# A change to a kernel

A Trainium2 kernel in raw Bass. Each change is traced through the code before it is run; then its result is given, and at the end why.

## The inputs

From the reference program:

~~~python
kernel_name = 'mk_decoder_preln_d1_seqx_r4_6592c0'
~~~

The reference program's inputs, by name, type and shape:

~~~text
x: float32 [32, 100, 256]
ctx_1024: float32 [32, 361, 256]
mask_Bx1x1xS2_if1: int32 [32, 1, 1, 361]
L0_attn_wq: float32 [1024, 256]
L0_attn_wk: float32 [1024, 256]
L0_attn_wv: float32 [1024, 256]
L0_attn_wo: float32 [256, 1024]
L0_xattn_Wq: float32 [256, 256]
L0_xattn_bq: float32 [256]
L0_xattn_Wk: float32 [256, 256]
L0_xattn_bk: float32 [256]
L0_xattn_Wv: float32 [256, 256]
L0_xattn_bv: float32 [256]
L0_xattn_Wo: float32 [256, 256]
L0_xattn_bo: float32 [256]
L0_ffn_centroids: float32 [8, 256]
L0_ffn_w1: float32 [8, 256, 1024]
L0_ffn_b1: float32 [8, 1024]
L0_ffn_w2: float32 [8, 1024, 256]
L0_ffn_b2: float32 [8, 256]
L0_ffn_gamma: float32 [8, 256]
L0_ffn_beta: float32 [8, 256]
~~~

## The kernel

This version passes the check below. Parts that the changes do not touch are left out, as marked.

~~~python
import math
from contextlib import ExitStack
import concourse.bass as bass
from concourse import mybir
F32 = mybir.dt.float32
F32R = mybir.dt.float32r
I32 = mybir.dt.int32
U32 = mybir.dt.uint32
ALU = mybir.AluOpType
ACT = mybir.ActivationFunctionType
AX_X = mybir.AxisListType.X
B, S, D = 32, 100, 256
KD = D // 128
# ... lines 14 to 18 left out
QT_TOK = QUAD * S
GH = 4
GB = H1 // GH
GQ = QUAD * GB
ROWS = S * O1 // HD1
NT = O1 // 128
# ... lines 25 to 29 left out
HG = 8
NEG = -1.0e30
E, F = 8, 1024
NF = F // 128
UNIT = 128
T = 2 * UNIT
# ... lines 36 to 43 stand in the diff
ROWW = D + 1
NO_TOKEN = 100000.0
def split3(pe, out, hi_l, lo_l, hi_r, lo_r, first, last):
    pe.matmul(out, hi_l, lo_r, start=first, stop=False)
    pe.matmul(out, lo_l, hi_r, start=False, stop=False)
    return pe.matmul(out, hi_l, hi_r, start=False, stop=last)
def constants(nc, c):
    with nc.semaphore("pool_step") as pool_step, nc.Block() as block:
        @block.gpsimd
        def _(pool):
# ... lines 54 to 62 left out
            pool.affine_select(out=c.ident[:], in_=c.ident[:], compare_op=ALU.not_equal, fill=1.0, base=0,
                               pattern=[[-1, 128]], channel_multiplier=1).then_inc(pool_step, 1)
            pool.affine_select(out=c.neg_ident[:], in_=c.neg_ident[:], compare_op=ALU.not_equal, fill=-1.0, base=0,
                               pattern=[[-1, 128]], channel_multiplier=1).then_inc(pool_step, 1)
            pool.affine_select(out=c.before[:], in_=c.before[:], compare_op=ALU.is_gt, fill=0.0, base=0,
                               pattern=[[1, S]], channel_multiplier=-1).then_inc(pool_step, 1)
            pool.affine_select(out=c.head_of_8[:], in_=c.head_of_8[:], compare_op=ALU.is_ge, fill=0.0, base=0,
                               pattern=[[-HD2, HG]], channel_multiplier=1).then_inc(pool_step, 1)
            pool.wait_ge(pool_step, 12)
            pool.affine_select(out=c.head_of_8[:], in_=c.head_of_8[:], compare_op=ALU.is_ge, fill=0.0, base=HD2 - 1,
                               pattern=[[HD2, HG]], channel_multiplier=-1).then_inc(pool_step, 1)
# ... lines 74 to 76 left out
        def _(dve):
# ... lines 78 to 89 left out
def stage_for_cross_attention(c, ctx, nc):
    at = [0]
# ... lines 92 to 103 left out
    at[0] = 2 * KD * O1 - 4 * (S // GB) * NT
# ... lines 105 to 112 left out
def self_attention(nc, c, x, wqkT, wvT, woT, v_dram, xs, cross):
    with ExitStack() as ctx:
        def sb(name, shape, dt=F32):
            return ctx.enter_context(nc.sbuf_tensor(name, shape, dt))
        def psum(name, shape, dt=F32):
            return ctx.enter_context(nc.psum_tensor(name, shape, dt))
        def sem(name):
            return ctx.enter_context(nc.semaphore(name))
# ... lines 121 to 157 left out
        PIECES = [(qk, half) for half in range(2) for qk in range(2)]
# ... lines 159 to 192 left out
        FQ, FV = KD, KD + 2 * NT
        FILLS = FV + 2 * QUAD
        EARLY = FQ + 10
# ... lines 196 to 202 left out
        def pair_keys(copy, r, a):
            rows = slice(64 * a, 64 * a + 64)
            out = k_pair[rows, r % 2, 0:GH * 2 * S].rearrange("p (h g j) -> p h g j", h=GH, g=2)[:, :, a, :]
            src = k_t[rows, r // GB, GH * S * (r % GB):GH * S * (r % GB + 1)]
# ... lines 207 to 222 left out
        def spread(copy, f, a):
            t, dst = (f - FQ) // 2, (q_t if (f - FQ) % 2 == 0 else k_t)
            src = bank(f)[64 * a:64 * a + 64, 0:QT_TOK].rearrange("p (i s) -> p i s", s=S)
# ... lines 226 to 229 left out
        def turned_part(r, a, odd):
            src = ps_ot[64 * a:64 * a + 64, 0:4 * S].rearrange("p (g w k two) -> p g w k two", g=2, w=2, two=2)
            dst = o_part[64 * odd:64 * odd + 64, r % 2].rearrange("p g (w a k) -> p g w a k", w=2, a=2)
# ... lines 233 to 237 left out
        def _(sp):
# ... lines 239 to 242 left out
            for n, (qk, half) in enumerate(PIECES):
                first = O1 * qk + O1 // 2 * half
# ... lines 245 to 302 left out
        def _(act):
# ... lines 304 to 375 left out
        def _(pool):
# ... lines 377 to 384 left out
            def split_weights(n):
                pool.wait_ge(piece_loaded[n], 32)
                for half in range(2):
                    hi, lo, src = columns(w_hi, n + 2, half), columns(w_lo, n + 2, half), columns(w_stage, n, half)
# ... lines 389 to 407 left out
            def split_outputs(q, r):
                s0 = SQ * (r % GB)
                hi, lo = (t[:, :, :, s0:s0 + SQ] for t in (o_hi, o_lo))
                src = o_part[:, r % 2].rearrange("p g (s t) -> p g t s", t=NT)
# ... lines 412 to 438 left out
        def _(dve):
# ... lines 440 to 446 left out
            def low_bits(n):
                dve.wait_ge(w_hi_ready, n + 1)
                hi, lo, src = (columns(t, *PIECES[n]) for t in (w_hi, w_lo, w_stage))
# ... lines 450 to 545 left out
        def _(pe):
# ... lines 547 to 682 left out
def row(b):
    return b if isinstance(b, int) else bass.ds(b, 1)
def cross_attention(nc, c, ctxT, wo, bo, kb_dram, kd, qd, ones_dram, centT, xs, moe):
    with ExitStack() as ctx:
        def sb(name, shape, dt=F32):
            return ctx.enter_context(nc.sbuf_tensor(name, shape, dt))
        def psum(name, shape, dt=F32):
            return ctx.enter_context(nc.psum_tensor(name, shape, dt))
        def sem(name):
            return ctx.enter_context(nc.semaphore(name))
# ... lines 693 to 720 left out
        o_t = sb("o_t2", [128, KD * S])
        cent = sb("cent", [128, KD, E])
        before_r = sb("before_r", [S, S], F32R)
# ... lines 724 to 732 stand in the diff
        r_rstd = sb("r_rstd", [S, 1])
        row_in = sb("row_in", [S, D])
        row_out = sb("row_out", [S, 2, ROWW])
        feats = sb("feats3", [S, D])
        f_t = sb("f_t3", [128, KD * S])
        found = sb("found", [S, 2, 2, E])
# ... lines 739 to 741 left out
        counts = sb("counts", [S, 2, E], F32R)
        place = sb("place", [S, 2, E])
        place_4 = sb("place_4", [S, 4])
        place_2 = sb("place_2", [S, 2])
        slot_f = sb("slot_f", [S, 1])
# ... lines 747 to 767 stand in the diff
        ps_o = psum("psb_o", [128, 512])
        ps_f = psum("psb_f", [128, 512])
        act_passed = c.act_passed
# ... lines 771 to 818 left out
        tables_ready = sem("tables_ready")
# ... lines 820 to 827 left out
        r_copied = sem("r_copied")
        choice = sem("choice")
        onehot_ready = sem("onehot_ready")
        counts_ready = sem("counts_ready")
# ... lines 832 to 838 stand in the diff
        FILLS = 10
        PACKS = 5
        def chosen(b):
            if not isinstance(b, int):
# ... lines 843 to 850 left out
        def exists(b, f):
            if f == RT:
                return not isinstance(b, int) or 3 <= b < B + 5
            return not isinstance(b, int) or 0 <= fill_of(b, f) < B
        def bank(p, f):
            return ps_p[(FILLS * p + f) % 2]
        def emptied(eng, b, f):
            n = fill_of(b, f)
            if f == RT:
                eng.wait_ge(r_copied, n + 1)
# ... lines 861 to 884 left out
        def _(sp):
            def ones(n):
                return ones_dram.rearrange("r n -> (r n)")[0:n].rearrange("(o n) -> o n", o=1)
            def context(b, p):
                reach(sp, c_lo_ready, b - 1)
                src = ctxT[row(b)].rearrange("o (k p) s -> p (o k) s", p=128) if not isinstance(b, int) else (
# ... lines 891 to 918 left out
            def pack(b, p, half):
# ... lines 920 to 930 left out
                for at, src in ((0, keys), (64, keys[0:32])):
                    sp.dma_start(k2[at:at + src.shape[0], p, us].rearrange("p u g n -> p (u g n)").bitcast(F32),
                                 src).then_inc(ready, 16)
# ... lines 934 to 950 left out
            for dst, src in ((c.gam, moe["gamma"]), (c.bet, moe["beta"]), (c.b1_sb, moe["b1"])):
                sp.dma_start(dst[:], src).then_inc(c.tables, 16)
            for dst, src in ((c.cen, moe["centroids"]), (c.b2_sb, moe["b2"])):
# ... lines 954 to 964 stand in the diff
            pool.memset(c_lo[:, :, :, S2:S2E].bitcast(F32), 0.0).then_inc(pad_ready, 1)
            def split_context(b, p):
# ... lines 967 to 972 left out
                pool.tensor_tensor(c_lo[:, p, :, 0:S2], c_t[p], c_hi[:, p, :, 0:S2].bitcast(F32),
                                   ALU.subtract).then_inc(c_lo_ready, 1)
            def inverse_root(b):
                pool.wait_ge(mv_ready, b + 1)
                pool.sem_inc(pool_passed, 1)
                pool.tensor_scalar(var_eps[:], mv[:, 1:2], EPS, None, ALU.add).then_inc(eps_added, 1)
                pool.wait_ge(eps_added, b + 1)
                pool.tensor_tensor(rstd[:], var_eps[:], c.minus_half[0:S, 0:1], ALU.pow).then_inc(rstd_ready, 1)
            def add_output_bias(b):
# ... lines 982 to 986 left out
                pool.tensor_tensor(xb, xb, bo_sb, ALU.add).then_inc(bo_added, 1)
# ... lines 988 to 1008 left out
            def add_counts(n, p):
                pool.wait_ge(onehot_ready, n + 1)
                reach(pool, counts_ready, n)
                pool.tensor_tensor(counts[:, 1 - p], counts[:, p].bitcast(F32), onehot[:, p].bitcast(F32),
                                   ALU.add).then_inc(counts_ready, 1)
            def send_rows(n, p):
                pool.wait_ge(r_copied, n + 3)
                reach(pool, routed[p], (n - p) * 8)
                pool.sem_inc(pool_passed, 1)
                pool.tensor_copy(row_out[:, p], at_batch(c.x, n, slice(0, ROWW))).then_inc(row_copied, 1)
                pool.tensor_tensor(place[:, 0], found[:, 1 - p, 1], region[:], ALU.add).then_inc(placing, 1)
                pool.wait_ge(placing, n * 5 + 1)
                pool.tensor_tensor(place[:, 1], place[:, 0], onehot[:, p].bitcast(F32), ALU.mult).then_inc(placing, 1)
                pool.wait_ge(placing, n * 5 + 2)
                pool.tensor_tensor(place_4[:], place[:, 1, 0:4], place[:, 1, 4:8], ALU.add).then_inc(placing, 1)
                pool.wait_ge(placing, n * 5 + 3)
                pool.tensor_tensor(place_2[:], place_4[:, 0:2], place_4[:, 2:4], ALU.add).then_inc(placing, 1)
                pool.wait_ge(placing, n * 5 + 4)
                pool.tensor_tensor(slot_f[:], place_2[:, 0:1], place_2[:, 1:2], ALU.add).then_inc(placing, 1)
# ... lines 1028 to 1032 left out
                if isinstance(n, int) and n == 0:
                    pool.wait_ge(c.xs_cleared, 16 * (QUADS - 1))
                pool.sem_inc(pool_passed, 1)
                pool.indirect_dma_start(out=xs, out_offset=bass.IndirectOffsetOnAxis(ap=slot[:, p:p + 1], axis=0),
# ... lines 1037 to 1042 stand in the diff
                    in_=c.x[:, n, :], in_offset=None).then_inc(routed[n % 2], 16)
            def routing(b, p):
                if not isinstance(b, int) or 0 <= b - 2 < B:
                    normalised_features(b - 2)
                _, found_now, placed_now = chosen(b)
                if found_now is not None:
                    add_counts(found_now, p)
                if placed_now is not None:
                    send_rows(placed_now, 1 - p)
# ... lines 1052 to 1061 left out
            pool.iota(c.x[:, :, D:ROWW].rearrange("s b o -> s (b o)"), pattern=[[S, B]], base=0, channel_multiplier=1,
                      allow_small_or_imprecise_dtypes=True).then_inc(tables_ready, 1)
            pool.iota(first_w[:], pattern=[[-1, E]], base=E, channel_multiplier=0,
                      allow_small_or_imprecise_dtypes=True).then_inc(tables_ready, 1)
            pool.memset(nan_w[:, 0:1], 0.5).then_inc(tables_ready, 1)
            pool.memset(nan_w[:, 1:E], 0.0).then_inc(tables_ready, 1)
# ... lines 1068 to 1083 stand in the diff
                if more(b, 1):
                    live(b + 1, 1 - p)
                    add_output_bias(b + 1)
# ... lines 1087 to 1098 left out
            for p in range(2):
                pool.wait_ge(routed[p], 16 * (B // 2))
        @block.scalar
        def _(act):
            act.wait_ge(w_loaded, 16 * 6)
            act.copy(wk_hi[:], wk_st).then_inc(w_hi_ready, 1)
            act.copy(wv_hi[:], wv_st).then_inc(w_hi_ready, 1)
            def x_turned(b, pp):
                act.wait_ge(xt_filled, b + 1)
                reach(act, q_filled, b)
                act.copy(x_t[:], bank(pp, XT)[:, 0:KD * S]).then_inc(xt_copied, 1)
# ... lines 1110 to 1129 left out
            def maxima(b, p, half):
# ... lines 1131 to 1136 left out
                act.dma_start(q2[97:98, p, 2 * half:2 * half + 2].rearrange("p u g (a s) -> p (u g a) s", a=2).bitcast(F32),
                              neg_max[:, half].unsqueeze(1).bitcast(F32)).then_inc(max_placed[half], 16)
# ... lines 1139 to 1146 left out
            def raw_out(b):
                act.wait_ge(pv_ready, b * 4 + 4)
                reach(act, raw_turned, b)
                act.copy(o_raw[:], ps_o[:, 0:4 * S]).then_inc(raw_copied, 1)
# ... lines 1151 to 1157 left out
            def routing(b, p):
                turned_now, found_now, placed_now = chosen(b)
                src = bank(p, RT)
# ... lines 1161 to 1167 stand in the diff
                ins.then_inc(r_copied, 1)
            keys(0, 0, 0)
            x_turned(0, 1)
# ... lines 1171 to 1225 left out
        def _(dve):
# ... lines 1227 to 1283 left out
            def choose(n, p, part):
                if part > 0:
                    dve.wait_ge(choice, n * 4 + part)
                if part == 0:
                    dve.wait_ge(r_copied, n + 2)
                    dve.reduce_max(top[:, 0:1], found[:, p, 0], AX_X).then_inc(choice, 1)
                elif part == 1:
                    dve.scalar_tensor_tensor(out=best[:, 0], in0=found[:, p, 0], scalar=top[:, 0:1], in1=first_w[:],
                                             op0=ALU.is_ge, op1=ALU.mult).then_inc(choice, 1)
                elif part == 2:
                    dve.tensor_tensor(best[:, 1], best[:, 0], nan_w[:], ALU.add).then_inc(choice, 1)
                elif part == 3:
                    dve.reduce_max(top[:, 1:2], best[:, 1], AX_X).then_inc(choice, 1)
# ... lines 1297 to 1301 left out
            def last_features(n):
                dve.wait_ge(r_rstd_ready, n + 1)
                dve.wait_ge(r_filled, n)
                dve.tensor_scalar(feats[:], c.x[:, n, 0:D], r_mv[:, 0:1], r_rstd[:], ALU.subtract,
                                  ALU.mult).then_inc(feats_ready, 1)
            def last_places(n):
                k, done = n - (B - LAST), 3 * (n - (B - LAST))
                dve.wait_ge(r_copied, n + 3)
                dve.tensor_tensor(place[:, 0], found[:, 1 - n % 2, 1], region[:], ALU.add).then_inc(last_placing, 1)
                dve.wait_ge(last_placing, done + 1)
                dve.tensor_tensor(place[:, 1], place[:, 0], onehot[:, n % 2].bitcast(F32), ALU.mult
                                  ).then_inc(last_placing, 1)
                dve.wait_ge(last_placing, done + 2)
# ... lines 1315 to 1376 stand in the diff
            keys(0, 0, 0)
            normalize(0)
# ... lines 1379 to 1389 left out
            dve.wait_ge(tables_ready, 8)
            def step(b, p):
                first = isinstance(b, int) and b == 0
# ... lines 1393 to 1419 left out
                if not (isinstance(b, int) and b < 2):
                    route_stats(b - 2)
                _, found_now, _ = chosen(b)
                for part in range(4):
                    if nxt:
                        maxima(b + 1, 1 - p, 10 + part, 11 + part)
                    if found_now is not None:
                        choose(found_now, p, part)
                    if part == 1 and not (isinstance(b, int) and b < 2):
                        route_moments(b - 2)
                if not first:
# ... lines 1431 to 1433 left out
                if found_now is not None:
                    choose(found_now, p, 4)
# ... lines 1436 to 1441 stand in the diff
                choose(B - 4, 0, part)
            quotients(B - 1)
# ... lines 1444 to 1449 left out
            for n in range(B - 3, B):
                for part in range(5):
# ... lines 1452 to 1458 stand in the diff
            pe.wait_ge(w_lo_ready, 1)
            pe.wait_ge(pad_ready, 2)
# ... lines 1461 to 1548 left out
            def routing(b, p):
                turned_now, found_now, placed_now = chosen(b)
# ... lines 1551 to 1557 left out
                if found_now is not None:
                    if isinstance(b, int) and b == 4:
                        pe.wait_ge(cent_loaded, 16)
                    pe.wait_ge(r_copied, found_now + 1)
# ... lines 1562 to 1564 left out
                if placed_now is not None:
                    pe.wait_ge(onehot_ready, placed_now + 1)
                    if isinstance(b, int) and b == 5:
                        pe.wait_ge(tables_ready, 8)
                    else:
# ... lines 1570 to 1575 stand in the diff
                ins.then_inc(r_filled, 1)
            keys(-2, 0, 0)
            turn_x(-3, 1)
# ... lines 1579 to 1595 left out
            def step(b, p):
                first = isinstance(b, int) and b == 0
# ... lines 1598 to 1667 left out
def over_batches(eng, emit):
    for b in range(6):
        emit(b, b % 2)
    with eng.Fori(3, B // 2 - 2) as i:
        emit(i * 2, 0)
# ... lines 1673 to 1678 stand in the diff
    c.w1_sb = sb("w1_sb", [128, 2, KD, F])
    c.w2_sb = sb("w2_sb", [128, 2, NF, D])
    c.gam = sb("gam", [128, KD, E])
# ... lines 1682 to 1685 left out
    c.tables = ctx.enter_context(nc.semaphore("tables4"))
    c.w_loaded = [ctx.enter_context(nc.semaphore(f"w4_loaded{n}")) for n in range(3)]
def place_of(j):
    same = sum(h == HALVES[j] for h in HALVES[:j])
    return same if HALVES[j] == 2 else BIG + same
def halves_until(j, step=1):
    return sum(HALVES[j % step:max(j, 0):step])
def expert_of(eng, c, j):
    at = place_of(j)
    return eng.value_load(c.tile_expert[0:1, at:at + 1], min_val=0, max_val=E - 1)
def load_rows(sp, c, j, xs):
    at, nh = place_of(j), HALVES[j]
    n = sp.value_load(c.tile_row[0:1, at:at + 1], min_val=0, max_val=E * MAXT * 2 // nh)
    src = xs.rearrange("(n t r) d -> n r t d", t=nh, r=UNIT)[bass.ds(n, 1)].rearrange("o r t d -> r (o t) d")
    sp.dma_start(c.rows[:, j % 3, 0:nh], src).then_inc(c.rows_loaded[j % 3], 16)
def load_weights(sp, c, j, w1_dst, w2_dst, w1, w2):
    e = expert_of(sp, c, j)
    sp.dma_start(w1_dst, w1[bass.ds(e, 1)].rearrange("o (k p) n -> p (o k) n", p=128)).then_inc(c.w_loaded[j % 3], 16)
    sp.dma_start(w2_dst, w2[bass.ds(e, 1)].rearrange("o (k p) n -> p (o k) n", p=128)).then_inc(c.w_loaded[j % 3], 16)
def experts(nc, c, xs, w1, w2, out):
    with ExitStack() as ctx:
        def sb(name, shape, dt=F32):
            return ctx.enter_context(nc.sbuf_tensor(name, shape, dt))
        def psum(name, shape, dt=F32):
            return ctx.enter_context(nc.psum_tensor(name, shape, dt))
        def sem(name):
            return ctx.enter_context(nc.semaphore(name))
        HID_ACT, HID_DVE = (0, 2, 4, 6, 7), (1, 3, 5)
        rows = c.rows
        w1_sb = [c.w1_sb[:, 0], c.w1_sb[:, 1], sb("w1_third", [128, KD, F])[:]]
        w2_sb = [c.w2_sb[:, 0], c.w2_sb[:, 1], sb("w2_third", [128, NF, D])[:]]
# ... lines 1717 to 1722 left out
        prod = sb("prod", [128, 2, D])
# ... lines 1724 to 1752 left out
        y_ready = sem("y4_ready")
        res_ready = sem("res_ready")
        scattered = c.scattered
# ... lines 1756 to 1764 stand in the diff
                reach(sp, y_filled, halves_until(j))
                load_weights(sp, c, j + 2, w1_sb[(j + 2) % 3], w2_sb[(j + 2) % 3], w1, w2)
        @block.gpsimd
        def _(pool):
            def roots(j):
                nh = HALVES[j]
                pool.wait_ge(moment_steps, 2 * halves_until(j + 1))
                pool.sem_inc(pool_passed, 1)
                pool.tensor_scalar(var_eps[:, 0, 0:nh], mv[:, 0:nh, 1], 1.0 + EPS, EPS * EPS, ALU.mult, ALU.add
                                   ).then_inc(root_steps, 1)
                pool.tensor_scalar(var_eps[:, 1, 0:nh], mv[:, 0:nh, 1], EPS, None, ALU.add).then_inc(root_steps, 1)
# ... lines 1776 to 1806 left out
        def _(act):
            act.wait_ge(c.tables, 16 * 5)
            def prepare(j):
                nh, e = HALVES[j], expert_of(act, c, j)
                act.wait_ge(turned, j + 1)
                act.sem_inc(act_passed, 1)
                for k in range(KD):
                    ins = act.activation(h_in[:, j % 2, k, 0:UNIT * nh], ps_x[:, T * k:T * k + UNIT * nh], ACT.Identity,
# ... lines 1815 to 1819 left out
            for j in range(TILES):
                nh, e = HALVES[j], expert_of(act, c, j)
                for f in HID_ACT:
                    act.wait_ge(hid_filled, NF * j + (f + 1))
                    if f == 0:
                        reach(act, y_filled, halves_until(j))
# ... lines 1826 to 1831 stand in the diff
        def _(dve):
            dve.wait_ge(c.tables, 16 * 5)
            def moments(j):
                dve.wait_ge(rows_loaded[j % 3], 16 * (j // 3 + 1))
                for t in range(HALVES[j]):
# ... lines 1837 to 1839 left out
                for t in range(HALVES[j]):
                    dve.bn_aggr(mv[:, t], stats[:, t]).then_inc(moment_steps, 1)
            def normalize(j):
                dve.wait_ge(root_steps, 3 * j + 3)
                reach(dve, turned, j)
                for t in range(HALVES[j]):
                    ins = dve.tensor_scalar(xhat[:, t], rows[:, j % 3, t, 0:D], mv[:, t, 0:1], rstd[:, 0, t:t + 1],
                                            ALU.subtract, ALU.mult)
# ... lines 1848 to 1853 left out
            def weigh(j):
# ... lines 1855 to 1857 left out
                dve.tensor_tensor(prod[:, 0:nh], feats[:, 0:nh], c.cen[:, bass.ds(e, 1), :].to_broadcast([128, nh, D]),
                                  ALU.mult).then_inc(weight_steps, 1)
                dve.wait_ge(weight_steps, 4 * j + 1)
                reach(dve, ez_ready, j)
                dve.tensor_reduce(z[:, 0:nh], prod[:, 0:nh], AX_X, ALU.add).then_inc(z_ready, 1)
# ... lines 1863 to 1865 left out
                dve.tensor_scalar(ez[:, 0:nh], ez[:, 0:nh], 1.0, None, ALU.add).then_inc(weight_steps, 1)
# ... lines 1867 to 1872 left out
            for j in range(TILES):
                nh, e = HALVES[j], expert_of(dve, c, j)
                for f in HID_DVE:
# ... lines 1876 to 1878 left out
                    dve.tensor_scalar(hid[:, f, 0:UNIT * nh], ps_h[f % 4][:, 0:UNIT * nh], c.b1_sb[:, f, bass.ds(e, 1)],
                                      0.0, ALU.add, ALU.max).then_inc(hid_dve, 1)
                    if f == 1 and j + 1 < TILES:
                        moments(j + 1)
# ... lines 1883 to 1888 stand in the diff
                reach(dve, scattered[j % 4], 16 * halves_until(j, 4))
                for t in range(nh):
                    n = halves_until(j) + t
                    dve.wait_ge(y_filled, n + 1)
                    dve.tensor_tensor(y[:, t], ps_y[n % 3][:, 0:D], c.b2_sb[:, bass.ds(e, 1), :].rearrange(
                        "p o d -> p (o d)"), ALU.add).then_inc(y_ready, 1)
                for t in range(nh):
                    dve.wait_ge(y_ready, halves_until(j) + t + 1)
                    dve.scalar_tensor_tensor(out=res[:, j % 4, t], in0=y[:, t], scalar=alpha[:, j % 2, t:t + 1],
                                             in1=xf[:, j % 2, t], op0=ALU.mult, op1=ALU.add).then_inc(res_ready, 1)
        @block.tensor
        def _(pe):
# ... lines 1901 to 1938 left out
def build(nc, ins, out):
    c = Shared()
    with ExitStack() as ctx:
        def sb(name, shape, dt=F32):
            return ctx.enter_context(nc.sbuf_tensor(name, shape, dt))
# ... lines 1944 to 1947 left out
        c.ones_r = sb("ones_r", [128, 128], F32R)
        c.before = sb("before", [S, S])
# ... lines 1950 to 1953 left out
        xs = nc.dram_tensor("routed_rows", (SLOTS, ROWW), F32, kind="Internal").ap()
        c.tile_expert = sb("tile_expert", [1, TILES], I32)
        c.tile_row = sb("tile_row", [1, TILES], I32)
        c.tiles_ready = ctx.enter_context(nc.semaphore("tiles_ready"))
        c.empty = sb("empty", [128, ROWW])
        c.xs_cleared = ctx.enter_context(nc.semaphore("xs_cleared"))
        c.scattered = [ctx.enter_context(nc.semaphore(f"scattered{p}")) for p in range(4)]
        c.act_passed = ctx.enter_context(nc.semaphore("act_passed"))
        c.dve_passed = ctx.enter_context(nc.semaphore("dve_passed"))
        c.pool_passed = ctx.enter_context(nc.semaphore("pool_passed"))
        constants(nc, c)
        kb_dram = nc.dram_tensor("key_bias_rows", (B, S2E), F32, kind="Internal").ap()
        kd = nc.dram_tensor("packed_keys", (2, 2, 128, KD * S2E), F32, kind="Internal").ap()
        qd = nc.dram_tensor("packed_queries", (2, 2, 128, KD, 2 * S), F32, kind="Internal").ap()
        ones_dram = nc.dram_tensor("ones_rows", (128, 128), F32, kind="Internal").ap()
        c.stage = sb("stage", [128, 2 * KD * O1])
        c.cross = {}
        stage_for_cross_attention(c, ctx, nc)
        cross = {"ctxT": ins["contextT"], "mask": ins["mask"], "maskT": ins["maskT"], "wq": ins["wq2T"],
                 "wk": ins["wk2T"], "wv": ins["wv2T"], "bq": ins["bq"], "bk": ins["bk"], "bv": ins["bv"], "qd": qd, "kb": kb_dram, "ones": ones_dram}
        self_attention(nc, c, ins["x"], ins["wqkT"], ins["wvT"], ins["woT"], v_dram, xs, cross)
# ... lines 1975 to 1980 stand in the diff
def kernel(**inputs):
    import numpy as _np
# ... lines 1983 to 1986 left out
    lay = {
        "x": a["x"],
        "wqkT": _np.concatenate([a["L0_attn_wq"].T, a["L0_attn_wk"].T], axis=1),
        "wvT": a["L0_attn_wv"].T,
        "woT": a["L0_attn_wo"].T,
        "contextT": a["ctx_1024"].transpose(0, 2, 1),
        "mask": a["mask_Bx1x1xS2_if1"].reshape(B, S2),
        "maskT": a["mask_Bx1x1xS2_if1"].reshape(B, S2).T,
        "wq2T": a["L0_xattn_Wq"].T.reshape(D, 2, 4, 2, 16).transpose(0, 1, 3, 4, 2).reshape(D, D),
# ... lines 1996 to 2012 left out
    arrays, ins = {}, {}
# ... lines 2014 to 2016 left out
        ins[name] = nc.dram_tensor(f"in_{name}", v.shape, _mybir.dt.from_np(v.dtype), kind="ExternalInput").ap()
# ... lines 2018 to 2021 left out
~~~

## The check

Each version is built for the chip and then run in the instruction-level simulator with its race detector on. The run must end, and the outputs must be finite and agree with the reference within bounds. A version can fail by a data race, a semaphore race, a deadlock, NaN or inf, wrong values, a read of memory that it has not written, or a refusal by the build. The simulator fills memory that was never written with NaN and refuses most reads of bytes that still belong to an earlier tile.

## Change 1, to the kernel above

~~~diff
--- before.py
+++ after.py
@@ -36,8 +36,9 @@
 BIG = B * S // T
 SMALL = (B * S + E * (UNIT - 1)) // UNIT - 2 * BIG
 TILES = BIG + SMALL
-PATTERN = (2, 2, 1, 2, 1)
-HALVES = PATTERN * (TILES // len(PATTERN))
+HALVES = (2, 2, 2, 1) + (2, 2, 1) * 2 + (2, 1) * 5
+EARLY_BATCHES = B - 6
+EARLY = -(-(S * EARLY_BATCHES - E * (T - 1)) // T)
 MAXT = (B * S + T - 1) // T
 REGION = MAXT * T
 SLOTS = E * REGION + T
@@ -724,9 +725,6 @@
         first_w = sb("first_w", [S, E])
         nan_w = sb("nan_w", [S, E])
         region = sb("region", [S, E])
-        steps = sb("steps", [1, 2, MAXT])
-        upto = sb("upto", [1, E, E])
-        tile_no = sb("tile_no", [1, TILES])
         r_stats = sb("r_stats", [S, 6])
         r_mv = sb("r_mv", [S, 2])
         r_var = sb("r_var", [S, 1])
@@ -747,21 +745,6 @@
         slot = sb("slot", [S, 2], U32)
         last_f = sb("last_f", [S, 1])
         last_slots = sb("last_slots", [S, LAST], U32)
-        free = [0]
-        def after_weights(*shape):
-            n = math.prod(shape)
-            free[0] += n
-            row = c.stage[0:1, free[0] - n:free[0]]
-            return row if len(shape) == 1 else row.rearrange("o (m n) -> o m n", n=shape[1])
-        full = after_weights(E, MAXT)
-        both = after_weights(E, E)
-        pairs, pair_end, wholes, capped, taken, units, alone, alone_end, shift = (after_weights(E) for _ in range(9))
-        past = after_weights(BIG, E)
-        past_n = after_weights(BIG, E)
-        expert_f = after_weights(BIG)
-        expert_c = after_weights(BIG)
-        first_f = after_weights(BIG)
-        row_f = after_weights(BIG)
         ps_p = [psum(f"psb_p{i}", [128, 512]) for i in range(2)]
         ps_s = [psum(f"psb_s{i}", [128, 512]) for i in range(2)]
         ps_t = [psum(f"psb_t{i}", [128, 512]) for i in range(2)]
@@ -832,7 +815,6 @@
         placing = sem("placing")
         slot_ready = sem("slot_ready")
         routed = [sem(f"routed{p}") for p in range(2)]
-        table = sem("table")
         last_placing = sem("last_placing")
         K0, Q0, K1, MT1, RT, V0, MT0, V1, V2, XT = range(10)
         KEYS = (K0, K1)
@@ -954,11 +936,14 @@
                 sp.dma_start(dst[:], src.rearrange("(o e) d -> o e d", o=1).to_broadcast([128, E, D])
                              ).then_inc(c.tables, 16)
             sp.wait_ge(c.tiles_ready, 2)
+            for p in range(2):
+                sp.wait_ge(routed[p], 16 * (EARLY_BATCHES // 2))
+            load_rows(sp, c, 0, xs)
             load_weights(sp, c, 0, c.w1_sb[:, 0], c.w2_sb[:, 0], moe["w1"], moe["w2"])
+            load_rows(sp, c, 1, xs)
+            load_weights(sp, c, 1, c.w1_sb[:, 1], c.w2_sb[:, 1], moe["w1"], moe["w2"])
             for p in range(2):
                 sp.wait_ge(routed[p], 16 * (B // 2))
-            load_rows(sp, c, 0, xs)
-            load_weights(sp, c, 1, c.w1_sb[:, 1], c.w2_sb[:, 1], moe["w1"], moe["w2"])
         @block.gpsimd
         def _(pool):
             pool.memset(c_hi[:, :, :, S2:S2E].bitcast(F32), 0.0).then_inc(pad_ready, 1)
@@ -1037,6 +1022,8 @@
                                         in_=row_out[:, p], in_offset=None).then_inc(routed[p], 16)
             def send_last_rows(n):
                 pool.wait_ge(slot_ready, n + 1)
+                if n < EARLY_BATCHES + 2:
+                    pool.wait_ge(routed[n % 2], 16 * (EARLY_BATCHES // 2))
                 pool.indirect_dma_start(
                     out=xs, out_offset=bass.IndirectOffsetOnAxis(ap=last_slots[:, n - (B - LAST):n - (B - LAST) + 1],
                                                                  axis=0),
@@ -1068,16 +1055,16 @@
             pool.memset(counts[:, 0].bitcast(F32), 0.0).then_inc(tables_ready, 1)
             pool.iota(region[:], pattern=[[REGION, E]], base=0, channel_multiplier=0,
                       allow_small_or_imprecise_dtypes=True).then_inc(tables_ready, 1)
-            pool.iota(steps[:], pattern=[[-UNIT, 2], [T, MAXT]], base=UNIT, channel_multiplier=0,
+            for kind, first in enumerate((UNIT, 0, T - 1)):
+                pool.iota(c.steps[:, kind], pattern=[[T, MAXT]], base=first, channel_multiplier=0,
+                          allow_small_or_imprecise_dtypes=True).then_inc(tables_ready, 1)
+            pool.iota(c.tile_no[:], pattern=[[1, BIG]], base=0, channel_multiplier=0,
                       allow_small_or_imprecise_dtypes=True).then_inc(tables_ready, 1)
-            for first, n in ((0, BIG), (BIG, SMALL)):
-                pool.iota(tile_no[:, first:first + n], pattern=[[1, n]], base=0, channel_multiplier=0,
-                          allow_small_or_imprecise_dtypes=True).then_inc(tables_ready, 1)
-            pool.iota(upto[:], pattern=[[1, E], [-1, E]], base=0, channel_multiplier=0,
+            pool.iota(c.upto[:], pattern=[[1, E], [-1, E]], base=0, channel_multiplier=0,
                       allow_small_or_imprecise_dtypes=True).then_inc(tables_ready, 1)
-            pool.wait_ge(tables_ready, 10)
-            pool.tensor_scalar(upto[:], upto[:], 0.0, None, ALU.is_ge).then_inc(tables_ready, 1)
             pool.wait_ge(tables_ready, 11)
+            pool.tensor_scalar(c.upto[:], c.upto[:], 0.0, None, ALU.is_ge).then_inc(tables_ready, 1)
+            pool.wait_ge(tables_ready, 12)
             def step(b, p):
                 if more(b, 3):
                     inverse_root(b + 3)
@@ -1161,7 +1148,11 @@
                 act.wait_ge(r_filled, fill_of(b, RT) + 1)
                 if turned_now is not None:
                     ins = act.copy(f_t[:], src[:, 2 * E:2 * E + KD * S])
-                parts = slice(0 if found_now is not None or b == B + 4 else 1, 2 if placed_now is not None else 1)
+                parts = slice(0 if found_now is not None else 1, 2 if placed_now is not None else 1)
+                if isinstance(b, int) and placed_now == EARLY_BATCHES:
+                    act.copy(c.totals[:, 0], src[0:1, 2 * E + KD * S:3 * E + KD * S])
+                if isinstance(b, int) and b == B + 4:
+                    act.copy(c.totals[:, 1], src[0:1, 0:E])
                 if parts.start < parts.stop:
                     ins = act.copy(found[:, p, parts], src[0:S, E * parts.start:E * parts.stop].rearrange(
                         "p (n e) -> p n e", e=E))
@@ -1315,62 +1306,6 @@
                 dve.tensor_reduce(last_f[:], place[:, 1], AX_X, ALU.add).then_inc(last_placing, 1)
                 dve.wait_ge(last_placing, done + 3)
                 dve.tensor_copy(last_slots[:, k:k + 1], last_f[:]).then_inc(slot_ready, 1)
-            def tiles():
-                n = [0]
-                def link(ins):
-                    n[0] += 1
-                    ins.then_inc(table, 1)
-                    dve.wait_ge(table, n[0])
-                dve.wait_ge(r_copied, B + 2)
-                total = found[0:1, (B + 4) % 2, 0]
-                def count(dst, kind):
-                    link(dve.tensor_tensor(full, total.unsqueeze(2).to_broadcast([1, E, MAXT]),
-                                           steps[:, kind].unsqueeze(1).to_broadcast([1, E, MAXT]), ALU.is_gt))
-                    link(dve.tensor_reduce(dst, full, AX_X, ALU.add))
-                def running(dst, src):
-                    link(dve.tensor_tensor(both, upto[:], src.unsqueeze(1).to_broadcast([1, E, E]), ALU.mult))
-                    link(dve.tensor_reduce(dst, both, AX_X, ALU.add))
-                def experts_of(at, n, end):
-                    link(dve.tensor_tensor(past[:, 0:n], end.unsqueeze(1).to_broadcast([1, n, E]),
-                                           tile_no[:, at:at + n].unsqueeze(2).to_broadcast([1, n, E]), ALU.is_le))
-                    link(dve.tensor_reduce(expert_f[:, 0:n], past[:, 0:n], AX_X, ALU.add))
-                    link(dve.tensor_scalar(expert_c[:, 0:n], expert_f[:, 0:n], float(E - 1), None, ALU.min))
-                    dve.tensor_copy(c.tile_expert[:, at:at + n], expert_c[:, 0:n]).then_inc(c.tiles_ready, 1)
-                def past_sum(n, of):
-                    link(dve.tensor_tensor(past_n[:, 0:n], past[:, 0:n], of.unsqueeze(1).to_broadcast([1, n, E]),
-                                           ALU.mult))
-                    link(dve.tensor_reduce(first_f[:, 0:n], past_n[:, 0:n], AX_X, ALU.add))
-                count(pairs, 0)
-                running(pair_end, pairs)
-                experts_of(0, BIG, pair_end)
-                past_sum(BIG, pairs)
-                link(dve.scalar_tensor_tensor(out=row_f, in0=expert_f, scalar=float(MAXT), in1=first_f,
-                                              op0=ALU.mult, op1=ALU.subtract))
-                link(dve.tensor_tensor(row_f, row_f, tile_no[:, 0:BIG], ALU.add))
-                link(dve.tensor_scalar(row_f, row_f, float(E * MAXT), None, ALU.min))
-                dve.tensor_copy(c.tile_row[:, 0:BIG], row_f).then_inc(c.tiles_ready, 1)
-                count(wholes, 1)
-                link(dve.tensor_scalar(capped, pair_end, float(BIG), None, ALU.min))
-                dve.tensor_copy(taken[:, 0:1], capped[:, 0:1])
-                link(dve.tensor_tensor(taken[:, 1:E], capped[:, 1:E], capped[:, 0:E - 1], ALU.subtract))
-                link(dve.tensor_tensor(units, wholes, pairs, ALU.add))
-                link(dve.scalar_tensor_tensor(out=alone, in0=taken, scalar=-2.0, in1=units, op0=ALU.mult, op1=ALU.add))
-                running(alone_end, alone)
-                experts_of(BIG, SMALL, alone_end)
-                link(dve.scalar_tensor_tensor(out=shift, in0=taken, scalar=-2.0, in1=alone, op0=ALU.mult,
-                                              op1=ALU.subtract))
-                link(dve.scalar_tensor_tensor(out=shift[:, 0:E - 1], in0=taken[:, 1:E], scalar=2.0,
-                                              in1=shift[:, 0:E - 1], op0=ALU.mult, op1=ALU.add))
-                past_sum(SMALL, shift)
-                row = row_f[:, 0:SMALL]
-                dve.wait_ge(c.tiles_ready, 2)
-                link(dve.scalar_tensor_tensor(out=row, in0=expert_f[:, 0:SMALL], scalar=float(2 * MAXT),
-                                              in1=first_f[:, 0:SMALL], op0=ALU.mult, op1=ALU.add))
-                link(dve.tensor_tensor(row, row, tile_no[:, BIG:TILES], ALU.add))
-                link(dve.scalar_tensor_tensor(out=row, in0=taken[:, 0:1].to_broadcast([1, SMALL]), scalar=2.0, in1=row,
-                                              op0=ALU.mult, op1=ALU.add))
-                link(dve.tensor_scalar(row, row, float(2 * E * MAXT), None, ALU.min))
-                dve.tensor_copy(c.tile_row[:, BIG:TILES], row).then_inc(c.tiles_ready, 1)
             norm_stats(0)
             low_bits(0, wk_hi, wk_lo, wk_st)
             low_bits(1, wv_hi, wv_lo, wv_st)
@@ -1436,6 +1371,8 @@
                 if nxt:
                     maxima(b + 1, 1 - p, 15, 16)
             over_batches(dve, step)
+            dve.wait_ge(r_copied, EARLY_BATCHES + 3)
+            early_tables(dve, c)
             route_stats(B - 2)
             route_moments(B - 2)
             for part in range(5):
@@ -1452,7 +1389,6 @@
                     choose(n, n % 2, part)
                 last_places(n - 1)
             last_places(B - 1)
-            tiles()
         @block.tensor
         def _(pe):
             pe.wait_ge(w_loaded, 16 * 6)
@@ -1570,6 +1506,9 @@
                         pe.wait_ge(counts_ready, placed_now)
                     pe.matmul(out[0:S, E:2 * E], before_r[:], onehot[:, 1 - p], start=True, stop=False)
                     ins = pe.matmul(out[0:S, E:2 * E], c.ones_r[0:S, 0:S], counts[:, 1 - p], start=False, stop=True)
+                if isinstance(b, int) and placed_now == EARLY_BATCHES:
+                    ins = pe.matmul(out[0:S, 2 * E + KD * S:3 * E + KD * S], c.ones_r[0:S, 0:S], counts[:, 1 - p],
+                                    start=True, stop=True)
                 if isinstance(b, int) and b == B + 4:
                     pe.wait_ge(counts_ready, B)
                     ins = pe.matmul(out[0:S, 0:E], c.ones_r[0:S, 0:S], counts[:, B % 2], start=True, stop=True)
@@ -1673,6 +1612,89 @@
         emit(i * 2 + 1, 1)
     for b in range(B - 4, B):
         emit(b, b % 2)
+def table_buffers(nc, c, ctx):
+    c.totals = ctx.enter_context(nc.sbuf_tensor("totals", [1, 2, E], F32))
+    c.steps = ctx.enter_context(nc.sbuf_tensor("steps", [1, 3, MAXT], F32))
+    c.tile_no = ctx.enter_context(nc.sbuf_tensor("tile_no", [1, BIG], F32))
+    c.upto = ctx.enter_context(nc.sbuf_tensor("upto", [1, E, E], F32))
+    c.table = ctx.enter_context(nc.semaphore("table"))
+    c.linked = 0
+    used = 0
+    c.tab = {}
+    for name, shape in (("full", (E, MAXT)), ("both", (E, E)), ("past", (BIG, E)), ("past_n", (BIG, E)),
+                        ("number", (BIG,)), ("expert", (BIG,)), ("first", (BIG,)), ("row", (BIG,)),
+                        *((name, (E,)) for name in ("floors", "pairs", "wholes", "early", "taken", "units", "left",
+                                                    "alone", "end", "capped", "shift"))):
+        n = math.prod(shape)
+        row = c.stage[0:1, used:used + n]
+        c.tab[name] = row if len(shape) == 1 else row.rearrange("o (m n) -> o m n", n=shape[1])
+        used += n
+def link(dve, c, ins):
+    c.linked += 1
+    ins.then_inc(c.table, 1)
+    dve.wait_ge(c.table, c.linked)
+def count(dve, c, dst, kind, which):
+    link(dve, c, dve.tensor_tensor(c.tab["full"], c.totals[:, which].unsqueeze(2).to_broadcast([1, E, MAXT]),
+                                   c.steps[:, kind].unsqueeze(1).to_broadcast([1, E, MAXT]), ALU.is_gt))
+    link(dve, c, dve.tensor_reduce(dst, c.tab["full"], AX_X, ALU.add))
+def running(dve, c, dst, src):
+    link(dve, c, dve.tensor_tensor(c.tab["both"], c.upto[:], src.unsqueeze(1).to_broadcast([1, E, E]), ALU.mult))
+    link(dve, c, dve.tensor_reduce(dst, c.tab["both"], AX_X, ALU.add))
+def shares(dve, c, dst, end, most):
+    capped = c.tab["capped"]
+    link(dve, c, dve.tensor_scalar(capped, end, float(most), None, ALU.min))
+    dve.tensor_copy(dst[:, 0:1], capped[:, 0:1])
+    link(dve, c, dve.tensor_tensor(dst[:, 1:E], capped[:, 1:E], capped[:, 0:E - 1], ALU.subtract))
+def fill_tables(dve, c, at, n, end, use, skip, size):
+    tab = c.tab
+    past, past_n, number, expert, first, row = (
+        tab[name][:, 0:n] for name in ("past", "past_n", "number", "expert", "first", "row"))
+    places = E * MAXT * size
+    link(dve, c, dve.tensor_tensor(past, end.unsqueeze(1).to_broadcast([1, n, E]),
+                                   c.tile_no[:, 0:n].unsqueeze(2).to_broadcast([1, n, E]), ALU.is_le))
+    link(dve, c, dve.tensor_reduce(number, past, AX_X, ALU.add))
+    link(dve, c, dve.tensor_scalar(expert, number, float(E - 1), None, ALU.min))
+    dve.tensor_copy(c.tile_expert[:, at:at + n], expert).then_inc(c.tiles_ready, 1)
+    shift = tab["shift"]
+    if skip is None:
+        link(dve, c, dve.tensor_scalar(shift, use, -1.0, None, ALU.mult))
+    else:
+        link(dve, c, dve.scalar_tensor_tensor(out=shift, in0=skip, scalar=-float(size), in1=use, op0=ALU.mult,
+                                              op1=ALU.subtract))
+        link(dve, c, dve.scalar_tensor_tensor(out=shift[:, 0:E - 1], in0=skip[:, 1:E], scalar=float(size),
+                                              in1=shift[:, 0:E - 1], op0=ALU.mult, op1=ALU.add))
+    link(dve, c, dve.tensor_tensor(past_n, past, shift.unsqueeze(1).to_broadcast([1, n, E]), ALU.mult))
+    link(dve, c, dve.tensor_reduce(first, past_n, AX_X, ALU.add))
+    link(dve, c, dve.scalar_tensor_tensor(out=row, in0=number, scalar=float(MAXT * size), in1=first, op0=ALU.mult,
+                                          op1=ALU.add))
+    link(dve, c, dve.tensor_tensor(row, row, c.tile_no[:, 0:n], ALU.add))
+    if skip is not None:
+        link(dve, c, dve.scalar_tensor_tensor(out=row, in0=skip[:, 0:1].to_broadcast([1, n]), scalar=float(size), in1=row,
+                                              op0=ALU.mult, op1=ALU.add))
+    link(dve, c, dve.tensor_scalar(row, row, float(places), None, ALU.min))
+    dve.tensor_copy(c.tile_row[:, at:at + n], row).then_inc(c.tiles_ready, 1)
+def early_tables(dve, c):
+    tab = c.tab
+    count(dve, c, tab["floors"], 2, 0)
+    running(dve, c, tab["end"], tab["floors"])
+    fill_tables(dve, c, 0, EARLY, tab["end"], tab["floors"], None, 1)
+    shares(dve, c, tab["early"], tab["end"], EARLY)
+def pair_tables(dve, c):
+    tab = c.tab
+    count(dve, c, tab["pairs"], 0, 1)
+    link(dve, c, dve.tensor_tensor(tab["left"], tab["pairs"], tab["early"], ALU.subtract))
+    running(dve, c, tab["end"], tab["left"])
+    fill_tables(dve, c, EARLY, BIG - EARLY, tab["end"], tab["left"], tab["early"], 1)
+def unit_tables(dve, c):
+    tab = c.tab
+    shares(dve, c, tab["taken"], tab["end"], BIG - EARLY)
+    link(dve, c, dve.tensor_tensor(tab["taken"], tab["taken"], tab["early"], ALU.add))
+    count(dve, c, tab["wholes"], 1, 1)
+    link(dve, c, dve.tensor_tensor(tab["units"], tab["wholes"], tab["pairs"], ALU.add))
+    link(dve, c, dve.scalar_tensor_tensor(out=tab["alone"], in0=tab["taken"], scalar=-2.0, in1=tab["units"],
+                                          op0=ALU.mult, op1=ALU.add))
+    running(dve, c, tab["end"], tab["alone"])
+    fill_tables(dve, c, BIG, SMALL, tab["end"], tab["alone"], tab["taken"], 2)
 def expert_buffers(nc, c, ctx):
     def sb(name, shape):
         return ctx.enter_context(nc.sbuf_tensor(name, shape, F32))
@@ -1756,9 +1778,9 @@
         block = ctx.enter_context(nc.Block())
         @block.sync
         def _(sp):
-            load_rows(sp, c, 1, xs)
-            sp.wait_ge(c.tiles_ready, 4)
             for j in range(TILES - 2):
+                if j + 2 == EARLY:
+                    sp.wait_ge(c.tiles_ready, 6)
                 reach(sp, xf_ready, j)
                 reach(sp, weight_steps, 4 * (j - 1) + 2)
                 load_rows(sp, c, j + 2, xs)
@@ -1826,6 +1848,8 @@
                     act.sem_inc(act_passed, 1)
                     act.activation(hid[:, f, 0:UNIT * nh], ps_h[f % 4][:, 0:UNIT * nh], ACT.Relu,
                                    bias=c.b1_sb[:, f, bass.ds(e, 1)]).then_inc(hid_act, 1)
+                if j + 1 == EARLY:
+                    act.wait_ge(c.tiles_ready, 6)
                 if j + 1 < TILES:
                     prepare(j + 1)
         @block.vector
@@ -1883,6 +1907,12 @@
                 if j + 1 < TILES:
                     normalize(j + 1)
                     weigh(j + 1)
+                if j == 0:
+                    pair_tables(dve, c)
+                if j == 1:
+                    unit_tables(dve, c)
+                if j + 1 == EARLY - 1:
+                    dve.wait_ge(c.tiles_ready, 6)
                 e = expert_of(dve, c, j)
                 dve.wait_ge(weight_steps, 4 * j + 4)
                 dve.wait_ge(xf_ready, j + 1)
@@ -1975,6 +2005,7 @@
         moe = {name: ins[name] for name in ("w1", "w2", "gamma", "beta", "b1", "b2", "centroids")}
         with ExitStack() as late:
             expert_buffers(nc, c, late)
+            table_buffers(nc, c, late)
             cross_attention(nc, c, ins["contextT"], ins["wo2T"], ins["bo"], kb_dram, kd, qd, ones_dram, ins["centT"],
                             xs, moe)
             experts(nc, c, xs, ins["w1"], ins["w2"], out.rearrange("b s d -> (b s) d"))
~~~

### Trace

1. Hunks in order.
- Constants: `HALVES` is a literal, `EARLY_BATCHES` and `EARLY` are new, `PATTERN` goes.
- Cross attention: `steps`, `upto`, `tile_no`, the stage views and `table` go.
- SP: two early row loads behind `routed` waits.
- Pool: a wait in `send_last_rows`; iotas now fill `c.steps`, `c.tile_no`, `c.upto`; `tables_ready` reaches 12.
- ACT: copies into `c.totals`; `found` part 0 is no longer copied at B+4.
- DVE: `tiles()` goes, `early_tables` comes after the batch loop.
- PE: one more matmul into columns 216:224 of the RT bank.
- New table functions. Experts: waits for `tiles_ready` 6, and pair and unit tables inside DVE's loop.
- Build: `table_buffers` opened in `late`.

2. Constants. BIG = 3200//256 = 12. SMALL = 4216//128 - 24 = 8. TILES = 20. The new `HALVES` has 4+6+10 = 20 entries, with 3+4+5 = 12 twos and 8 ones, so `place_of` gives 0..11 and 12..19. EARLY_BATCHES = 26. EARLY = -(-560//256) = 3, and the first three entries are 2. The `EARLY` in `self_attention` is a local. No printed line still uses `PATTERN`.

3. Are there always three full early tiles? After 26 batches there are 2600 rows. With at most 255 left over in each of 8 experts, at least 560 rows lie in full tiles, and a multiple of 256 makes that at least 768, or 3 tiles. Kind 2 counts `total > 255 + 256m`, which is floor(total/256).

4. Is `totals[:, 0]` the sum over batches 0..25? `cent_loaded` at b = 4 and `tables_ready` at b = 5 put found at b-4 and placed at b-5, so placed 26 falls at b = 31, p = 1. `over_batches` emits 28..31 as Python ints, so the guard fires. `add_counts(25, 1)` writes `counts[:, 0]`; the matmul reads `counts[:, 1 - p]` = `counts[:, 0]` after the `counts_ready` wait on 26. The next writer of that half is `add_counts(27, 1)`. It waits for onehot 27, whose `choose` waits for `r_copied` 29, which follows this RT fill. No overwrite is possible before the read.

5. PSUM. Columns 216:224 follow the turned features at 16:216, inside 512. `start=True` clears the bank's bits, as the Trainium skill's PSUM page says, but the group at E:2E has already stopped, so nothing is left to accumulate. `ins` is now the last matmul and carries `r_filled`; matmuls complete in order. ACT copies `src[0:1, 216:224]` before the `found` copy that increments `r_copied`. ACT is strict FIFO on the ScalarE queue, and the f_t copy relies on the same later increment.

6. At b = 36: found is None, placed is 31, so `parts` is slice(1, 2) and `ins` is a real copy. `totals[:, 1]` takes columns 0:E from the B+4 matmul.

7. Does DVE's `wait_ge(r_copied, 29)` deadlock? `choose(27)` in step 31 already waits for n+2 = 29. It adds no new edge.

8. `tables_ready`: x, first_w, two nan_w, counts, region make 6; three steps 9; tile_no 10; upto 11. The wait is 11, then the scalar op gives 12. DVE's and PE's waits for 8 still cover the first six. `early_tables` reads `c.upto`; Pool passed its wait for 12 before the counts that led to `r_copied` 29, so it is ordered.

9. The stage bytes. The views need 104+64+96+96+48+88 = 496 floats from column 0. The removed `after_weights` views used 480 from the same column. `early_tables` runs earlier than `tiles()` did, while the tail of the block is active. Is anything alive there? The name and `at = [0]` suggest the first staged weight, KD*D = 512 floats, which is consumed at the start; lines 92 to 103 and 105 to 112 are left out, so this rests on that reading.

10. Semaphores on the early load. SP waits for `routed[p]` 208, 13 scatters each. Could batch 26 or 27 contribute? Batch 26 through `send_rows` does `reach(pool, routed[0], 26*8)` = 208 first. Batch 27 in `send_last_rows` has 27 < 28 and waits for `routed[1]` 208. Batches 28 and later follow on the same Pool queue. Thus 208 can be met only by the first thirteen.

11. DRAM. SP reads early tiles of `xs` while Pool scatters 26..31. An early tile lies below 256*floor(early count/256) of its expert, and later rows go at or above the early count, so the bytes are disjoint. Does the detector look at real rows? Scatters of opposite parity (`routed[p]` orders only equal parity) were already unordered on the same tensor, which only real addresses can clear. All 256 rows of an early tile were written by batches 0..25.

12. Table arithmetic. Early: shift = -floors, row = 13e - end[e-1] + i, correct. `shares` with 3 gives early per expert; pairs ≥ floors ≥ early since 256f > 128+256(f-1). Pair tiles: shift[k] = early[k+1] - early[k] - left[k], plus `skip[:, 0:1]`, sums to early[e] - end[e-1], correct. Past the last expert, row is 104 + i - total, clamped to 104, the spare tile in SLOTS. Units use size 2: taken = min share of 9 plus early, alone = wholes + pairs - 2*taken; start 26e + 2*taken[e], correct. Here units count 128-row units: floor steps at 128+256m and 256m together give ceil(total/128).

13. DVE ordering inside the tables. Each RAW goes through `link`, apart from `dst[:, 0:1]` in `shares`, which is followed by a linked op on the same in-order queue before any reader. The buffers `row` and `expert` are rewritten many links after the copies that read them. `fill_tables` raises `tiles_ready` by 2 each time: 2, 4, 6. All operands are fp32 on one partition of SBUF, legal for VectorE.

14. Experts. SP j = 0 loads tile 2 from index 2, an early entry. At j = 1, tile 3 is index 12 and SP waits for 6. DVE j = 1 does `weigh(2)`, then `unit_tables`, then waits for 6; at j = 2 it may use tile 3. ACT waits for 6 at j = 2 before `prepare(3)`. Concurrent loads touch indices 0..2 only, while DVE writes 3..11 and 12..19. Whether Pool or PE reads `tile_expert` is in left-out lines.

15. Is there a cycle? DVE reaches `unit_tables` needing rows 2 (SP j = 0), weights 1 (loaded in the earlier block), and ACT's work through `prepare(2)`; none stands behind a wait for 6. SP's weights 2 need `y_filled` 0. No cycle.

16. Slots. Rows 0, 1, 2 fill three slots before reuse. Load j+2 reuses j-1 after its guards, and `halves_until` follows the new tuple. Space grows by about half a KiB in the expert phase; the total cannot be formed.

17. Weighing: no fault was found. The riskiest new access is SP's read of `xs` beside later scatters, closed by `sp.wait_ge(routed[p], 16 * (EARLY_BATCHES // 2))` with the Pool wait for n < 28 and the floor count. What remains open is the unseen use of the stage and of the expert table. The forecast is a pass.

Verdict before the run: it passes the check (chance of passing: 83 in 100).

### Result

The version passed the check.

## Why change 1 passed

A near version failed with a semaphore race:

~~~text
SemaphoreRace: Pool (I-5399) increments semaphore 239:routed1 from 208 to 224 and is not ordered after SP (I-4673)'s wait for it >= 208, which can be met by Pool (I-5351) (incremented it to 208) and also by this update: on hardware the wait may pass after either.
~~~

From that version to this one:

~~~diff
--- before.py
+++ after.py
@@ -1023,4 +1023,6 @@
             def send_last_rows(n):
                 pool.wait_ge(slot_ready, n + 1)
+                if n < EARLY_BATCHES + 2:
+                    pool.wait_ge(routed[n % 2], 16 * (EARLY_BATCHES // 2))
                 pool.indirect_dma_start(
                     out=xs, out_offset=bass.IndirectOffsetOnAxis(ap=last_slots[:, n - (B - LAST):n - (B - LAST) + 1],
~~~

Most at risk was SP's new early load. It reads `xs` after `sp.wait_ge(routed[p], 16 * (EARLY_BATCHES // 2))`, a wait for 208, while scatters of later batches still raise the same semaphores. With 26 early batches, 208 must mean that the thirteen early scatters of that parity have landed.

For batch 26, `send_rows` already has `reach(pool, routed[p], (n - p) * 8)`, which is 208 on `routed[0]`. `send_last_rows` had no such wait. The near version differs only there. Its message has a Pool update of routed1 from 208 to 224 that is not ordered after SP's wait for 208. Early engine completions of the 14th odd scatter, likely batch 27, could fill the count before the 13th, batch 25, has fully landed. SP could then pass at 208 with batch 25's rows missing (not run).

The added guard, `if n < EARLY_BATCHES + 2:` with a Pool wait for 208, holds batch 27 until the odd batches 1 to 25 are counted. Batches 28 and later are issued behind it on Pool, and SP's wait for `routed[0]` is covered by batch 26's.

The deciding rule is the message's: no later update may be able to meet the wait. The Trainium skill's DMA page gives the hardware ground: with two DMAs in flight on one semaphore, the later one's early engine completions can fill the count before the earlier one has fully landed. The early rows themselves are safe because `early_tables` counts full 256-row tiles from totals of batches 0 to 25.

The trace in hindsight. Step 10 decided it: batch 26 is held by `send_rows`, batch 27 by the new guard, and the later batches are issued behind both.

False in step 13: "All operands are fp32". The final copies write `c.tile_expert` and `c.tile_row`, both declared `I32`.

The recounts agree: 560 rows and so at least 768, wait 208, columns 216:224, 496 stage floats against 480, `tiles_ready` 2, 4, 6.

Step 9 rests on left-out staging lines and a guess about which weight is staged first. Step 10's placing of batch 27 in `send_last_rows` needs `LAST`, which is not printed; the near run makes it likely. Step 11's account of how the detector compares scatters is inferred. The pass settles, for the simulator only, the stage reuse and the left-out readers of `tile_expert` from steps 9 and 14.

To carry over. When a wait for a part-way count is added to a semaphore that later DMAs also raise, check at every issuer of those later DMAs that it waits for that same count, or is ordered after the wait itself, before issuing the first one past it.
